# A change to a kernel

A Trainium2 kernel in Tile for eight cores. Each change is traced through the code before it is run; then its result is given, and at the end why.

## The inputs

From the reference program:

~~~python
kernel_name = 'mk_xattn_seq_d2_seqx_r4_cb2633'
~~~

The reference program's inputs, by name, type and shape, before any split over the cores:

~~~text
x: bfloat16 [32, 112, 512]
ctx_2048: bfloat16 [32, 375, 512]
mask_Bx1xSxS2_ff0: bfloat16 [32, 1, 112, 375]
L0_xattn_Wq: bfloat16 [512, 512]
L0_xattn_bq: bfloat16 [512]
L0_xattn_Wk: bfloat16 [512, 128]
L0_xattn_bk: bfloat16 [128]
L0_xattn_Wv: bfloat16 [512, 128]
L0_xattn_bv: bfloat16 [128]
L0_xattn_Wo: bfloat16 [512, 512]
L0_xattn_bo: bfloat16 [512]
L0_xattn_gamma: bfloat16 [512]
L0_xattn_beta: bfloat16 [512]
L1_xattn_Wq: bfloat16 [512, 512]
L1_xattn_bq: bfloat16 [512]
L1_xattn_Wk: bfloat16 [512, 128]
L1_xattn_bk: bfloat16 [128]
L1_xattn_Wv: bfloat16 [512, 128]
L1_xattn_bv: bfloat16 [128]
L1_xattn_Wo: bfloat16 [512, 512]
L1_xattn_bo: bfloat16 [512]
L1_xattn_gamma: bfloat16 [512]
L1_xattn_beta: bfloat16 [512]
~~~

## The kernel

This version passes the check below.

~~~python
from concourse import masks, mybir
B16 = mybir.dt.bfloat16
F32 = mybir.dt.float32
ALU = mybir.AluOpType
ACTF = mybir.ActivationFunctionType
ET = mybir.EngineType
NB, L, S, H = 4, 112, 375, 512
NC, SC = 3, 125
CSHIFT = 65.0
RMAX, RMIN = 3.4e29, 2.4e-36
MPOS, MLOW, MOFF = 1.0, -60.0, -200.0
EPS = 1e-6
R0 = 64
NG = 272
def input_shard_spec():
    return {
        "x": (("core_a", "core_b", "hbm"), None, None),
        "ctx_2048": (("core_a", "core_b", "hbm"), None, None),
        "mask_Bx1xSxS2_ff0": (("core_a", "core_b", "hbm"), None, None, None),
    }
def kernel(tc, ins, outs):
    nc = tc.nc
    out = outs[0]
    W = [{k: ins[f"L{l}_xattn_{k}"] for k in ("Wq", "bq", "Wk", "bk", "Wv", "bv", "Wo", "bo", "gamma", "beta")}
         for l in range(2)]
    with tc.sbuf_pool(name="res", bufs=1) as res:
        flag, kept = fast_path(tc, nc, ins, out, W, res)
        with tc.If(flag < 128 * NG, preferred_fallthrough_block=False):
            exact_path(tc, nc, ins, out, W, kept)
def fast_path(tc, nc, ins, out, W, res):
    x_d, ctx_d, mask_d = ins["x"], ins["ctx_2048"], ins["mask_Bx1xSxS2_ff0"]
    V, P, A, PE = nc.vector, nc.gpsimd, nc.scalar, nc.tensor
    with tc.sbuf_pool(name="fp", bufs=1) as fp, \
         tc.sbuf_pool(name="wk", bufs=2) as wk, \
         tc.sbuf_pool(name="pp", bufs=11) as ppool, \
         tc.psum_pool(name="ps_s", bufs=3) as ps_s, \
         tc.psum_pool(name="ps_m", bufs=2) as ps_m, \
         tc.manual_schedule(engines={ET.PE, ET.DVE, ET.Activation, ET.Pool}):
        ctx = [fp.tile([128, NC, H], B16, name=f"ctx{b}") for b in range(NB)]
        xin = [fp.tile([L, H], B16, name=f"xin{b}") for b in range(NB)]
        wq = [fp.tile([128, 4, H], B16, name=f"wq{l}") for l in range(2)]
        wqp = [res.tile([128, 4, 4, 128], B16, name=f"wqp{l}") for l in range(2)]
        wkk = [fp.tile([128, 4, 128], B16, name=f"wk{l}") for l in range(2)]
        wv = res.tile([128, 2, 4, 128], B16, name="wv")
        wo = [res.tile([128, 4, H], B16, name=f"wo{l}") for l in range(2)]
        brow = [fp.tile([5, 128], B16, name=f"brow{l}") for l in range(2)]
        mrow = fp.tile([NB, S], B16, name="mrow")
        vecs = {(k, l): res.tile([L, H], B16, name=f"{k}{l}b") for k in ("bo", "gamma", "beta") for l in range(2)}
        junk = fp.tile([128, 512], B16, name="junk")
        def wview(a):
            return a[:, :].rearrange("(k p) n -> p k n", p=128)
        def cview_w(a):
            return a[:, :].rearrange("(p k) n -> p k n", k=4)
        dq = nc.sync.dma_start
        cview = [ctx_d[b].rearrange("(c s) d -> s c d", s=SC) for b in range(NB)]
        dq(out=ctx[0][0:SC, 0, :], in_=cview[0][:, 0, :])
        A.dma_start(out=xin[0][:], in_=x_d[0])
        dq(out=wkk[0][:], in_=cview_w(W[0]["Wk"]))
        for i, q in ((0, A.dma_start), (1, dq)):
            q(out=wq[0][:, 2 * i:2 * i + 2, :], in_=wview(W[0]["Wq"])[:, 2 * i:2 * i + 2, :])
            if i == 0:
                A.dma_start(out=mrow[:], in_=mask_d[:, 0, 0, :])
        def load_b(l, q):
            q(out=brow[l][0:4, :].rearrange("j (g d) -> j g d", d=16),
              in_=W[l]["bq"][:].rearrange("(g j d) -> j g d", j=4, d=16))
            q(out=brow[l][4:5, :], in_=W[l]["bv"][:].unsqueeze(0))
        dq(out=ctx[0][0:SC, 1:3, :], in_=cview[0][:, 1:3, :])
        for l in range(2):
            dq(out=wv[:, l], in_=cview_w(W[l]["Wv"]))
        dq(out=ctx[1][0:SC], in_=cview[1])
        dq(out=xin[1][:], in_=x_d[1])
        def load_wo(l):
            v = W[l]["Wo"][:, :].rearrange("(g j d) n -> g d j n", j=4, d=16)
            for g in range(8):
                dq(out=wo[l][16 * g:16 * g + 16, :, :], in_=v[g])
        load_wo(0)
        for k in ("bo", "gamma", "beta"):
            dq(out=vecs[k, 0][:], in_=W[0][k][:].partition_broadcast(L))
        for b in (2, 3):
            dq(out=ctx[b][0:SC], in_=cview[b])
            dq(out=xin[b][:], in_=x_d[b])
            if b == 2:
                dq(out=wkk[1][:], in_=cview_w(W[1]["Wk"]))
        dq(out=wq[1][:], in_=wview(W[1]["Wq"]))
        load_wo(1)
        for k in ("bo", "gamma", "beta"):
            dq(out=vecs[k, 1][:], in_=W[1][k][:].partition_broadcast(L))
        V.memset(junk[:], 0.0)
        A.preload_act_table(ACTF.Exp)
        ident = res.tile([128, 128], B16, name="ident")
        masks.make_identity(nc, ident[:])
        for l in range(2):
            load_b(l, P.dma_start)
        eo = fp.tile([128, 2], F32, name="eo")
        ctxT = res.tile([128, 4, NB * NC, 128], B16, name="ctxT")
        K = res.tile([128, 2, NB, 2, NC, 128], B16, name="K")
        P.memset(ctxT[:, :, :, SC:128], 0.0)
        P.memset(K[:, :, :, :, :, SC:128].rearrange("p l b e c s -> p (l b e c) s"), 0.0)
        mhalf = res.tile([L, 1], F32, name="mhalf")
        P.memset(mhalf[:], -0.5)
        eps = fp.tile([L, 1], F32, name="eps")
        P.memset(eps[:], EPS)
        Vp = [fp.tile([SC, NC, 2, 8, 32], B16, name=f"Vp{b}") for b in range(NB)]
        Q = [[pl.tile([128, 4, L], B16, name=f"Q{l}{b}") for b in range(NB)] for l, pl in enumerate((res, fp))]
        resid = [[pl.tile([L, H], B16, name=f"r{l}{b}") for b in range(NB)] for l, pl in enumerate((res, fp))]
        x1 = [res.tile([L, H], B16, name=f"x1{b}") for b in range(NB)]
        O = [[fp.tile([128, 448], B16, name=f"O{b}") for b in range(NB)]] * 2
        Rc = fp.tile([128, 16, 16], F32, name="Rc")
        P.memset(Rc[:], 1.0)
        good = fp.tile([128, NG], B16, name="good")
        flj = fp.tile([1, NG], B16, name="flj")
        P.memset(good[:], 1.0)
        ones = res.tile([128, 1], B16, name="ones")
        P.memset(ones[:], 1.0)
        fl = res.tile([1, 1], F32, name="fl")
        fls = res.tile([1, 8, 1], F32, name="fls")
        fli = res.tile([1, 1], mybir.dt.int32, name="fli")
        bT = res.tile([128, 2, 5], F32, name="bT")
        bvT = [fp.tile([128, L], B16, name=f"bvT{l}") for l in range(2)]
        bobc = [res.tile([L, H], F32, name=f"bobc{l}") for l in range(2)]
        emb = fp.tile([SC, NC, NB], B16, name="emb")
        emf = fp.tile([SC, NC, NB], F32, name="emf")
        pieces = [(0, 0, L), (1, 0, L), (2, 0, L), (3, 0, R0), (3, R0, L - R0)]
        mine = [fp.tile([n, H], B16, name=f"mine{i}") for i, (_, _, n) in enumerate(pieces)]
        every = [fp.tile([n, 8, H], B16, name=f"every{i}") for i, (_, _, n) in enumerate(pieces)]
        wt = ps_m.tile([128, 448], F32, name="warm", tag="misc")
        for _ in range(5):
            PE.matmul(out=wt[:], lhsT=junk[:, 0:128], rhs=junk[:, 0:448], start=True, stop=True)
        idv = ident[:, :].rearrange("p (a e d) -> p a e d", e=2, d=16)
        for e in range(2):
            V.tensor_reduce(out=eo[:, e:e + 1], in_=idv[:, :, e, :], op=ALU.add, axis=mybir.AxisListType.XY)
        lowq = []
        def pop():
            if lowq:
                lowq.pop(0)()
        def flush():
            while lowq:
                pop()
        def mt(shape, dt, name):
            return ps_m.tile(shape, dt, name=name, tag="misc")
        def perm(l, j, eng, ks=slice(0, 4)):
            src = wq[l][:].rearrange("p k (g j d) -> p k g j d", j=4, d=16)[:, ks, :, j, :]
            dst = wqp[l][:].rearrange("p k j (g d) -> p k j g d", d=16)[:, ks, j, :, :]
            if eng is A:
                A.copy(out=dst, in_=src)
            else:
                eng.tensor_copy(out=dst, in_=src)
        def ctx_tr(m, b, c, i):
            for k in range(4):
                PE.transpose(out=m[:, i, k, 0:SC], in_=ctx[b][0:SC, c, :].rearrange("s (p k) -> s k p", k=4)[:, k, :],
                             identity=ident[0:SC, 0:SC])
        def t_T(b, cs):
            m = mt([128, len(cs), 4, 128], B16, "mct")
            for i, c in enumerate(cs):
                ctx_tr(m, b, c, i)
            V.tensor_copy(out=ctxT[:, :, b * NC + cs[0]:b * NC + cs[-1] + 1, 0:SC].rearrange("p k c s -> p c k s"),
                          in_=m[:, :, :, 0:SC])
            pop()
        def kmm(dst, l, b, c0, c1):
            for k in range(4):
                PE.matmul(out=dst, lhsT=wkk[l][:, k, :], rhs=ctxT[:, k, b * NC + c0:b * NC + c1, 0:SC],
                          start=(k == 0), stop=(k == 3))
        def t_K(l, b):
            m = mt([128, NC, SC], F32, "mk")
            kmm(m[:], l, b, 0, NC)
            ks = wk.tile([128, 1], F32, name="ks")
            kj = wk.tile([128, 75], F32, name="kj")
            V.tensor_scalar(out=kj[:], in0=m[:].rearrange("p c (a f) -> p (c a) f", f=5)[:, :, 2],
                            scalar1=1.0 / 75, scalar2=0.0, op0=ALU.mult, op1=ALU.add, accum_out=ks[:])
            pop()
            kc = wk.tile([128, NC, SC], B16, name="kc")
            V.tensor_scalar(out=kc[:], in0=m[:], scalar1=ks[:], scalar2=None, op0=ALU.subtract)
            pop()
            for e, eng in ((0, V), (1, V if (l, b) == (0, 1) else P)):
                eng.tensor_scalar(out=K[:, l, b, e, :, 0:SC], in0=kc[:], scalar1=eo[:, e:e + 1], scalar2=None,
                                  op0=ALU.mult)
        def t_V(b, l):
            m = mt([128, NC, 128], F32, "mv")
            for c in range(NC):
                for k in range(4):
                    PE.matmul(out=m[:, c], lhsT=ctxT[:, k, b * NC + c, :], rhs=wv[:, l, k, :],
                              start=(k == 0), stop=(k == 3))
            for c in range(NC):
                V.tensor_scalar(out=Vp[b][:, c, l, :, 0:16], in0=m[0:SC, c].rearrange("p (g d) -> p g d", d=16),
                                scalar1=emf[:, c, b:b + 1], scalar2=None, op0=ALU.mult)
                pop()
        def em_fill(b):
            for c in range(NC):
                P.tensor_copy(out=Vp[b][:, c, :, :, 16:32].rearrange("p l g d -> p (l g) d"),
                              in_=emb[:, c, b:b + 1].unsqueeze(2).to_broadcast([SC, 16, 16]))
        def x_tr(m, src):
            for k in range(4):
                PE.transpose(out=m[:, k, :], in_=src[:, 128 * k:128 * k + 128], identity=ident[0:L, 0:L])
        xts = {}
        def t_xT(l, b):
            m = mt([128, 4, L], B16, "mxt")
            x_tr(m, xin[b] if l == 0 else x1[b])
            xt = wk.tile([128, 4, L], B16, name="xt")
            V.tensor_copy(out=xt[:], in_=m[:])
            pop()
            xts[l, b] = xt
        def qmm(m, l, xt, j):
            for k in range(4):
                PE.matmul(out=m, lhsT=wqp[l][:, k, j, :], rhs=xt[:, k, :], start=(k == 0), stop=(k == 3))
        def qev(l, b, m, j0, j1):
            V.tensor_tensor(out=Q[l][b][:, j0:j1, :], in0=m,
                            in1=bT[:, l, j0:j1].unsqueeze(2).to_broadcast([128, j1 - j0, L]),
                            op=ALU.add)
        def t_Q(l, b):
            xt = xts.pop((l, b))
            m = mt([128, 4, L], F32, "mq")
            for j in range(4):
                qmm(m[:, j, :], l, xt, j)
            qev(l, b, m[:], 0, 4)
            pop()
        def t_BO(l):
            m = mt([L, H], F32, "mbo")
            for j in range(4):
                PE.matmul(out=m[:], lhsT=bvT[l][:], rhs=wo[l][:, j, :], start=(j == 0), stop=(j == 3))
            V.tensor_tensor(out=bobc[l][:], in0=m[:], in1=vecs["bo", l][:], op=ALU.add)
        def t_bT(l):
            mb = mt([128, 5], B16, "mb")
            PE.transpose(out=mb[:], in_=brow[l][:], identity=ident[0:5, 0:5])
            V.tensor_copy(out=bT[:, l, :], in_=mb[:])
            P.tensor_copy(out=bvT[l][:], in_=bT[:, l, 4:5].to_broadcast([128, L]))
        def t_resid0(b):
            P.tensor_tensor(out=resid[0][b][:], in0=xin[b][:], in1=bobc[0][:], op=ALU.add)
        def t_OP(l, b, r0, n, dst, last=False):
            flush()
            m = mt([n, H], F32, "mo")
            PE.matmul(out=m[:], lhsT=ident[0:L, r0:r0 + n], rhs=resid[l][b][:], start=True, stop=False)
            for j in range(4):
                if n == L:
                    lhsT = O[l][b][:, L * j:L * j + L]
                else:
                    o = 4 * r0 + n * j
                    lhsT = O[l][b][:, o:o + n]
                PE.matmul(out=m[:], lhsT=lhsT, rhs=wo[l][:, j, :], start=False, stop=(j == 3))
            if last == "centered":
                return ln_centered(m, n, dst)
            parts = ln_parts(m, l, n, dst, last)
            for p in parts:
                p()
        def ln_parts(m, l, n, dst, last):
            st = wk.tile([n, 6], F32, name="st")
            mv = wk.tile([n, 2], F32, name="mvv")
            rs = wk.tile([n, 1], F32, name="rs")
            t = wk.tile([n, H], F32, name="t")
            def ln0():
                V.bn_stats(out=st[:], in_=m[:])
            def ln1():
                V.bn_aggr(out=mv[:], in_=st[:])
                P.tensor_scalar(out=rs[:], in0=mv[:, 1:2], scalar1=EPS, scalar2=None, op0=ALU.add)
                P.tensor_tensor(out=rs[:], in0=rs[:], in1=mhalf[0:n], op=ALU.pow)
            def ln2():
                V.scalar_tensor_tensor(out=t[:], in0=m[:], scalar=mv[:, 0:1], in1=vecs["gamma", l][0:n, :],
                                       op0=ALU.subtract, op1=ALU.mult)
                if not last:
                    P.tensor_scalar(out=t[:], in0=t[:], scalar1=rs[:, 0:1], scalar2=None, op0=ALU.mult)
                    P.tensor_tensor(out=dst[:], in0=t[:], in1=vecs["beta", l][0:n, :], op=ALU.add)
            def ln3():
                V.scalar_tensor_tensor(out=dst[:], in0=t[:], scalar=rs[:, 0:1], in1=vecs["beta", l][0:n, :],
                                       op0=ALU.mult, op1=ALU.add)
            return [ln0, ln1, ln2] + ([ln3] if last else [])
        def wo_center(j):
            w = wo[1][:, j, :]
            wj = wk.tile([128, H], B16, name="wj")
            ws = wk.tile([128, 1], F32, name="ws")
            V.tensor_scalar(out=wj[:], in0=w, scalar1=1.0 / H, scalar2=0.0, op0=ALU.mult, op1=ALU.add,
                            accum_out=ws[:])
            P.tensor_scalar(out=w, in0=w, scalar1=ws[:], scalar2=None, op0=ALU.subtract)
        def resid_center():
            rf = wk.tile([L, H], F32, name="t")
            rsum = wk.tile([L, 1], F32, name="rsum")
            V.scalar_tensor_tensor(out=rf[:], in0=x1[3][:], scalar=1.0, in1=bobc[1][:], op0=ALU.mult, op1=ALU.add,
                                   accum_out=rsum[:])
            V.tensor_scalar(out=rsum[:], in0=rsum[:], scalar1=1.0 / H, scalar2=None, op0=ALU.mult)
            P.tensor_scalar(out=resid[1][3][:], in0=rf[:], scalar1=rsum[:], scalar2=None, op0=ALU.subtract)
        def ln_centered(m, n, dst):
            sq = wk.tile([n, H], B16, name="wj")
            ss = wk.tile([n, 1], F32, name="ss")
            sd = wk.tile([n, 1], F32, name="sd")
            rs = wk.tile([n, 1], F32, name="rs")
            t = wk.tile([n, H], F32, name="t")
            def a():
                A.activation(out=sq[:], in_=m[:], func=ACTF.Square, accum_out=ss[:])
                A.activation(out=sd[:], in_=ss[:], func=ACTF.Sqrt, scale=1.0 / H, bias=eps[0:n])
            def b():
                V.tensor_tensor(out=t[:], in0=m[:], in1=vecs["gamma", 1][0:n, :], op=ALU.mult)
            def c():
                V.reciprocal(out=rs[:], in_=sd[:])
                V.scalar_tensor_tensor(out=dst[:], in0=t[:], scalar=rs[:, 0:1], in1=vecs["beta", 1][0:n, :],
                                       op0=ALU.mult, op1=ALU.add)
            return a, b, c
        def t_resid1(b):
            P.tensor_tensor(out=resid[1][b][:], in0=x1[b][:], in1=bobc[1][:], op=ALU.add)
        units = [(l, b, h, c) for l in range(2) for b in range(NB) for h in range(2) for c in range(NC)]
        NU = len(units)
        pt = {}
        def width(g):
            l, b, h, _ = units[3 * g]
            if (l, b) != (1, 3):
                return 224
            return 4 * (R0 if h == 0 else L - R0)
        def scores(u):
            l, b, h, c = units[u]
            w = width(u // 3)
            sa = [ps_s.tile([128, 2, 512], F32, name="sc", tag="sc") for _ in range(2)]
            for _ in range(2 if 43 <= u < 45 else 0):
                PE.matmul(out=sa[0][:, 0, 0:448], lhsT=junk[:, 0:128], rhs=junk[:, 0:448], start=True, stop=True,
                          skip_group_check=True)
            for e in range(2):
                for r in range(4):
                    rows = slice(32 * r, 32 * r + 32)
                    if (l, b) == (1, 3):
                        rhs = Q[l][b][rows, :, R0 * h:R0 * h + w // 4]
                    else:
                        rhs = Q[l][b][rows, 2 * h:2 * h + 2, :]
                    PE.matmul(out=sa[r // 2][:, r % 2, w * e:w * e + w], lhsT=K[rows, l, b, e, c, :], rhs=rhs,
                              start=True, stop=True, tile_position=(32 * r, 0), skip_group_check=True)
            if u >= 45:
                for i in range(4):
                    PE.matmul(out=sa[i // 2][:, i % 2, 384:512], lhsT=junk[:, 0:128], rhs=junk[:, 0:128],
                              start=True, stop=True, skip_group_check=True)
            return sa
        def exps(u, sa):
            w = width(u // 3)
            pt[u] = []
            for i in range(2):
                p = ppool.tile([SC, 2, 512], B16, name="pt", tag="pt")
                A.activation(out=p[:, :, 0:2 * w], in_=sa[i][0:SC, :, 0:2 * w], func=ACTF.Exp, bias=-CSHIFT,
                             scale=0.25)
                pt[u].append(p)
        d1s = {}
        def av_part(g, t, c):
            l, b, h, _ = units[3 * g]
            w = width(g)
            p = pt.pop(3 * g + c)
            for e in range(2):
                for q in range(4):
                    PE.matmul(out=t[32 * q:32 * q + 32, w * e:w * e + w],
                              lhsT=Vp[b][:, c, l, 2 * q + e, :], rhs=p[q // 2][:, q % 2, w * e:w * e + w],
                              start=(c == 0 and e == 0), stop=(c == 2), tile_position=(0, 32 * q),
                              skip_group_check=True)
        def av_end(g, t):
            w = width(g)
            d1 = wk.tile([128, 512], F32, name="d1")
            V.transpose(out=d1[:, 0:2 * w], in_=t[:, 0:2 * w])
            d1s[g] = d1
        def av(g):
            t = mt([128, 512], F32, "nd")
            for c in range(NC):
                av_part(g, t, c)
            av_end(g, t)
        def norm(g):
            l, b, h, _ = units[3 * g]
            w = width(g)
            m = w // 32
            d1 = d1s.pop(g)[:, 0:2 * w].rearrange("p (e m k) -> p e m k", e=2, k=32)
            ot = wk.tile([128, 8, 2, 16], B16, name="ot")
            rc = Rc[:, g, 0:2 * m].rearrange("p (e m) -> p e m", e=2)
            o0 = 4 * R0 * h if (l, b) == (1, 3) else 224 * h
            lowq.extend([
                lambda: V.reciprocal(out=rc, in_=d1[:, :, :, 16]),
                lambda: V.tensor_tensor(out=ot[:, 0:m].rearrange("p m e d -> p e m d"), in0=d1[:, :, :, 0:16],
                                        in1=rc.unsqueeze(3).to_broadcast([128, 2, m, 16]), op=ALU.mult),
                lambda: V.transpose(out=O[l][b][:, o0:o0 + w], in_=ot[:, 0:m].rearrange("p m e d -> p (m e d)")),
            ])
        mrows = {}
        def ld_mask(b):
            mrows[b] = [wk.tile([L - 1, S], B16, name=f"mrow{i}") for i in range(2)]
            for i in range(2):
                dq(out=mrows[b][i][:], in_=mask_d[b, 0, i:i + L - 1, :])
        def ck_mask(b):
            e = wk.tile([L - 1, S], B16, name="meq")
            n = wk.tile([L - 1, 1], F32, name="meqn")
            up, dn = mrows.pop(b)
            V.scalar_tensor_tensor(out=e[:], in0=up[:], scalar=1.0, in1=dn[:], op0=ALU.mult, op1=ALU.is_equal,
                                   accum_out=n[:])
            V.tensor_scalar(out=good[0:L - 1, 256 + b:257 + b], in0=n[:], scalar1=float(S), scalar2=None,
                            op0=ALU.is_equal)
        def ck_row():
            m = mt([SC, NC, NB], B16, "mrt")
            for c in range(NC):
                PE.transpose(out=m[:, c, :], in_=mrow[:, SC * c:SC * c + SC], identity=ident[0:4, 0:4])
            e = wk.tile([SC, NC, NB], F32, name="mre")
            V.tensor_scalar(out=e[:], in0=m[:], scalar1=MOFF, scalar2=None, op0=ALU.is_le)
            V.scalar_tensor_tensor(out=e[:], in0=m[:], scalar=MLOW, in1=e[:], op0=ALU.is_ge, op1=ALU.max)
            V.scalar_tensor_tensor(out=good[0:SC, 260:272].rearrange("p (c b) -> p c b", b=NB), in0=m[:],
                                   scalar=MPOS, in1=e[:], op0=ALU.is_le, op1=ALU.mult)
        def ck_rc(g0, g1):
            src = Rc[:, g0:g1, :].rearrange("p g r -> p (g r)")
            n = 16 * (g1 - g0)
            cl = wk.tile([128, n], F32, name=f"cl{g0}")
            V.tensor_scalar(out=cl[:], in0=src, scalar1=RMIN, scalar2=None, op0=ALU.is_ge)
            V.scalar_tensor_tensor(out=good[:, 16 * g0:16 * g1], in0=src, scalar=RMAX, in1=cl[:], op0=ALU.is_le,
                                   op1=ALU.mult)
        bg = {i: [] for i in range(NU + 1)}
        bg[1] += [(t_V, 0, 0), (em_fill, 1)]
        bg[2] += [(t_T, 1, (0, 1)), (t_xT, 0, 1)]
        bg[3] += [(t_T, 1, (2,)), (t_Q, 0, 1)]
        bg[4] += [(t_K, 0, 1)]
        bg[5] += [(t_xT, 0, 2), (t_V, 1, 0)]
        bg[8] += [(t_BO, 0)] + [(t_resid0, b) for b in range(NB)]
        bg[9] += [(t_bT, 1)]
        for b in range(1, 8):
            o, l = 6 * b, b // 4
            nl, nb = (b + 1) // 4, (b + 1) % 4
            ml, mb_ = (b + 2) // 4, (b + 2) % 4
            pl, pb = (b - 1) // 4, (b - 1) % 4
            if b < 7:
                if nl == 0:
                    bg[o] += [(t_T, nb, (0, 1))]
                    bg[o + 1] += [(t_T, nb, (2,))]
                    bg[o + 2] += [(em_fill, nb)]
                bg[o + 1] += [(t_Q, nl, nb)]
                bg[o + 2] += [(t_K, nl, nb)]
                bg[o + 5] += [(t_V, nb, nl)]
                if b < 6:
                    bg[o + 3] += [(t_xT, ml, mb_)]
            if pl == 0:
                bg[o + 4] += [(t_OP, pl, pb, 0, L, x1[pb])]
            else:
                bg[o + {6: 4, 7: 2}.get(b, 4)] += [(t_OP, pl, pb, 0, L, mine[pb], b >= 6)]
            if l == 1 and b < 7:
                bg[(27, 31, 37)[b - 4]] += [(t_resid1, b - 4)]
        bg[26] += [(t_BO, 1)]
        for j in range(4):
            bg[8 + j] += [(perm, 1, j, P)]
        for b in range(NB):
            bg[(20, 23, 26, 30)[b]] += [(ld_mask, b)]
            bg[(25, 29, 31, 37)[b]] += [(ck_mask, b)]
            bg[(11, 17, 19, 23)[b]] += [(wo_center, b)]
        bg[35] += [(resid_center,)]
        bg[19] += [(ck_row,)]
        bg[41] += [(ck_rc, 0, 13)]
        sends = {35: 0, 41: 1, 44: 2}
        def warm(n):
            for _ in range(n):
                PE.matmul(out=wt[:], lhsT=junk[:, 0:128], rhs=junk[:, 0:448], start=True, stop=True)
        def keep_warm(n):
            t = mt([128, 448], F32, "kw")
            for _ in range(n):
                PE.matmul(out=t[:], lhsT=junk[:, 0:128], rhs=junk[:, 0:448], start=True, stop=True)
        def add_zero(t, w, n):
            for _ in range(n):
                PE.matmul(out=t[:, 0:w], lhsT=junk[:, 0:128], rhs=junk[:, 0:w], start=False, stop=False,
                          skip_group_check=True)
        pm = ps_s.tile([128, 2, 4, 256], B16, name="p0", tag="sc")
        pk = ps_s.tile([128, 2, 512], F32, name="p1", tag="sc")
        px = ps_s.tile([128, 2, 4, 256], B16, name="p2", tag="sc")
        ctx_tr(pm, 0, 0, 0)
        V.tensor_copy(out=ctxT[:, :, 0, 0:SC], in_=pm[:, 0, :, 0:SC])
        for k in range(4):
            PE.transpose(out=px[:, 0, k, 0:L], in_=xin[0][:, 128 * k:128 * k + 128], identity=ident[0:L, 0:L])
        xt0 = wk.tile([128, 4, L], B16, name="xt")
        V.tensor_copy(out=xt0[:], in_=px[:, 0, :, 0:L])
        kmm(pk[:, 0, 0:SC], 0, 0, 0, 1)
        for j in range(2):
            perm(0, j, V, slice(0, 2))
        ks0 = wk.tile([128, 1], F32, name="ks")
        kj0 = wk.tile([128, 75], F32, name="kj")
        V.tensor_scalar(out=kj0[:, 0:25], in0=pk[:, 0, 0:SC].rearrange("p (a f) -> p a f", f=5)[:, :, 2],
                        scalar1=1.0 / 25, scalar2=0.0, op0=ALU.mult, op1=ALU.add, accum_out=ks0[:])
        def kev0(c, src):
            V.scalar_tensor_tensor(out=K[:, 0, 0, :, c, 0:SC], in0=src.unsqueeze(1).to_broadcast([128, 2, SC]),
                                   scalar=ks0[:], in1=eo[:].unsqueeze(2).to_broadcast([128, 2, SC]),
                                   op0=ALU.subtract, op1=ALU.mult)
        mb = px[:, 1, 0, 0:5]
        PE.transpose(out=mb, in_=brow[0][:], identity=ident[0:5, 0:5])
        V.tensor_copy(out=bT[:, 0, :], in_=mb)
        warm(3)
        kev0(0, pk[:, 0, 0:SC])
        perm(0, 0, V, slice(2, 4))
        perm(0, 1, A, slice(2, 4))
        pq = ps_s.tile([128, 2, 512], F32, name="p3", tag="sc")
        for ks in ((0, 1), (2, 3)):
            for j in range(2):
                for k in ks:
                    PE.matmul(out=pq[:, 0, L * j:L * j + L], lhsT=wqp[0][:, k, j], rhs=xt0[:, k, :],
                              start=(k == 0 and j == 0), stop=(k == 3), skip_group_check=True)
        mm = mt([SC, NC, 4], B16, "mm")
        for c in range(NC):
            PE.transpose(out=mm[:, c, :], in_=mrow[:, SC * c:SC * c + SC], identity=ident[0:4, 0:4])
        A.activation(out=emb[:], in_=mm[:], func=ACTF.Exp)
        qev(0, 0, pq[:, 0, 0:2 * L].rearrange("p (j l) -> p j l", l=L), 0, 2)
        mc1 = mt([128, 1, 4, 128], B16, "mct")
        ctx_tr(mc1, 0, 1, 0)
        V.tensor_copy(out=ctxT[:, :, 1, 0:SC], in_=mc1[:, 0, :, 0:SC])
        sa = scores(0)
        exps(0, sa)
        mk1 = mt([128, SC], F32, "mk1")
        kmm(mk1[:], 0, 0, 1, 2)
        mc2 = mt([128, 1, 4, 128], B16, "mct")
        ctx_tr(mc2, 0, 2, 0)
        kev0(1, mk1[:])
        V.tensor_copy(out=ctxT[:, :, 2, 0:SC], in_=mc2[:, 0, :, 0:SC])
        V.tensor_copy(out=emf[:], in_=emb[:])
        em_fill(0)
        perm(0, 2, P)
        perm(0, 3, P)
        def t_K02():
            mk2 = mt([128, SC], F32, "mk2")
            kmm(mk2[:], 0, 0, 2, 3)
            kev0(2, mk2[:])
        def t_Q0b():
            m = mt([128, 2, L], F32, "mq0")
            for j in range(2):
                qmm(m[:, j, :], 0, xt0, 2 + j)
            qev(0, 0, m[:], 2, 4)
            P.tensor_copy(out=bvT[0][:], in_=bT[:, 0, 4:5].to_broadcast([128, L]))
        bg[0] = [(t_K02,), (t_Q0b,)]
        groups = [list(range(8))]
        parts = [(0, 0, L), (1, 0, L), (2, 0, 64), (2, 64, L), (3, 0, R0), (4, 0, L - R0)]
        with tc.collective(replica_groups=groups, shared_outs=[e[:] for e in every] + [fls[:]], sems=7) as cc:
            sems = cc.sems
            def send(i):
                for k, (j, p0, p1) in enumerate(parts):
                    if j == i:
                        cc.remote_dma_broadcast_einops(every[i][p0:p1], mine[i][p0:p1], remote_sem=sems[k],
                                                       repeat="R p f -> S p R f")
            for u in range(NU):
                if u == 45:
                    av_part(14, nd14, 2)
                    av_end(14, nd14)
                nxt = sa46 if u == 45 else scores(u + 1) if u + 1 < NU else None
                if u > 0:
                    exps(u, sa)
                sa = nxt
                if u % 3 == 0 and u > 0:
                    if u != 45:
                        av(u // 3 - 1)
                    norm(u // 3 - 1)
                for t in bg[u]:
                    t[0](*t[1:])
                if u % 3 == 2:
                    flush()
                if u in sends:
                    send(sends[u])
                if u == 43:
                    nd14 = mt([128, 512], F32, "nd")
                    av_part(14, nd14, 0)
                    av_part(14, nd14, 1)
                if u == 44:
                    sa46 = scores(46)
                if u == 46:
                    ndl = mt([128, 512], F32, "nd")
                    av_part(15, ndl, 0)
                if u == 45:
                    flush()
                if u == 47:
                    A.preload_act_table(ACTF.Sqrt)
                    av_part(15, ndl, 1)
            av_part(15, ndl, 2)
            sq0, t0, fin0 = t_OP(1, 3, 0, R0, mine[3], "centered")
            sq0()
            av_end(15, ndl)
            norm(15)
            flush()
            ck_rc(13, 16)
            t0()
            sq1, t1, fin1 = t_OP(1, 3, R0, L - R0, mine[4], "centered")
            mg = ps_s.tile([128, 2, 512], F32, name="mg", tag="sc")
            PE.matmul(out=mg[0:1, 0, 0:NG], lhsT=ones[:], rhs=good[:], start=True, stop=True)
            fin0()
            send(3)
            sq1()
            A.activation(out=flj[:], in_=mg[0:1, 0, 0:NG], func=ACTF.Identity, accum_out=fl[:])
            cc.remote_dma_broadcast_einops(fls[:], fl[:], remote_sem=sems[6], repeat="R p f -> S p R f")
            t1()
            fin1()
            send(4)
            for k, (i, p0, p1) in enumerate(parts):
                cc.wait_inc(sems[k], 16, acquire=[every[i][p0:p1]])
            cc.wait_inc(sems[6], 16, acquire=[fls[:]])
            V.tensor_reduce(out=fli[:], in_=fls[:], op=ALU.min, axis=mybir.AxisListType.XY)
        ov = out.rearrange("(r b) l d -> b l r d", b=NB)
        for i, p0, p1 in parts:
            b, r0, _ = pieces[i]
            dq(out=ov[b][r0 + p0:r0 + p1], in_=every[i][p0:p1])
        flag = nc.values_load(fli[0:1, 0:1], min_val=0, max_val=128 * NG)
    kept = dict(ctxT=ctxT, K=K, Q0=Q[0], wqp=wqp, wv=wv, wo=wo, bT=bT, bobc=bobc, vecs=vecs, resid0=resid[0], x1=x1,
                ident=ident, mhalf=mhalf)
    return flag, kept
def exact_path(tc, nc, ins, out, W, k):
    V, P, A, PE = nc.vector, nc.gpsimd, nc.scalar, nc.tensor
    ident, wo, vecs = k["ident"], k["wo"], k["vecs"]
    mask_d = ins["mask_Bx1xSxS2_ff0"]
    with tc.sbuf_pool(name="xr", bufs=1) as xr, \
         tc.sbuf_pool(name="xw", bufs=2) as xw, \
         tc.psum_pool(name="xs", bufs=2) as xs, \
         tc.psum_pool(name="xm", bufs=2) as xm:
        yo = [xr.tile([L, H], B16, name=f"yo{b}") for b in range(NB)]
        ev = [xr.tile([L, 8, H], B16, name=f"ev{b}") for b in range(NB)]
        for l in range(2):
            for b in range(NB):
                mk = xw.tile([L, S], B16, name="xmask")
                nc.gpsimd.dma_start(out=mk[:], in_=mask_d[b, 0])
                if l == 0:
                    q = k["Q0"][b]
                else:
                    tp = xm.tile([128, 4, L], B16, name="xtp", tag="xm")
                    for i in range(4):
                        PE.transpose(out=tp[:, i, :], in_=k["x1"][b][:, 128 * i:128 * i + 128],
                                     identity=ident[0:L, 0:L])
                    xt = xw.tile([128, 4, L], B16, name="xxt")
                    V.tensor_copy(out=xt[:], in_=tp[:])
                    mq = xm.tile([128, 4, L], F32, name="xmq", tag="xm")
                    for j in range(4):
                        for i in range(4):
                            PE.matmul(out=mq[:, j, :], lhsT=k["wqp"][1][:, i, j, :], rhs=xt[:, i, :],
                                      start=(i == 0), stop=(i == 3))
                    q = xw.tile([128, 4, L], B16, name="xq")
                    V.tensor_tensor(out=q[:], in0=mq[:], in1=k["bT"][:, 1, 0:4].unsqueeze(2).to_broadcast([128, 4, L]),
                                    op=ALU.add)
                vm = xm.tile([128, NC, 128], F32, name="xvm", tag="xm")
                for c in range(NC):
                    for i in range(4):
                        PE.matmul(out=vm[:, c], lhsT=k["ctxT"][:, i, b * NC + c, :], rhs=k["wv"][:, l, i, :],
                                  start=(i == 0), stop=(i == 3))
                v = xw.tile([SC, NC, 128], B16, name="xv")
                V.tensor_copy(out=v[:], in_=vm[0:SC])
                o = xw.tile([L, 4, 8, 16], B16, name="xo")
                for g in range(8):
                    r, e = g // 2, g % 2
                    rows = slice(32 * r, 32 * r + 32)
                    for j in range(4):
                        sp = xs.tile([L, NC, SC], F32, name="xsp", tag="sp")
                        PE.matmul(out=sp[:], lhsT=q[rows, j, :], rhs=k["K"][rows, l, b, e, :, 0:SC],
                                  start=True, stop=True, tile_position=(32 * r, 0))
                        sc = xw.tile([L, S], F32, name="xsc")
                        V.scalar_tensor_tensor(out=sc[:], in0=sp[:].rearrange("p c s -> p (c s)"), scalar=0.25,
                                               in1=mk[:], op0=ALU.mult, op1=ALU.add)
                        mx = xw.tile([L, 1], F32, name="xmx")
                        V.tensor_reduce(out=mx[:], in_=sc[:], op=ALU.max, axis=mybir.AxisListType.X)
                        V.tensor_scalar(out=sc[:], in0=sc[:], scalar1=mx[:], scalar2=None, op0=ALU.subtract)
                        p = xw.tile([L, S], B16, name="xp")
                        dn = xw.tile([L, 1], F32, name="xdn")
                        A.activation(out=p[:], in_=sc[:], func=ACTF.Exp, accum_out=dn[:])
                        V.reciprocal(out=dn[:], in_=dn[:])
                        pT = xm.tile([SC, NC, L], B16, name="xpT", tag="xm")
                        for c in range(NC):
                            PE.transpose(out=pT[:, c, :], in_=p[:, SC * c:SC * c + SC], identity=ident[0:L, 0:L])
                        pt = xw.tile([SC, NC, L], B16, name="xpt")
                        V.tensor_copy(out=pt[:], in_=pT[:])
                        om = xs.tile([L, 16], F32, name="xom", tag="om")
                        for c in range(NC):
                            PE.matmul(out=om[:], lhsT=pt[:, c, :], rhs=v[:, c, 16 * g:16 * g + 16],
                                      start=(c == 0), stop=(c == NC - 1))
                        V.tensor_scalar(out=o[:, j, g, :], in0=om[:], scalar1=dn[:], scalar2=None, op0=ALU.mult)
                oT = xm.tile([128, 4, L], B16, name="xoT", tag="xm")
                for j in range(4):
                    PE.transpose(out=oT[:, j, :], in_=o[:, j].rearrange("p g d -> p (g d)"), identity=ident[0:L, 0:L])
                os = xw.tile([128, 4, L], B16, name="xos")
                V.tensor_copy(out=os[:], in_=oT[:])
                rs_ = k["resid0"][b]
                if l == 1:
                    rs_ = xw.tile([L, H], B16, name="xrs")
                    V.tensor_tensor(out=rs_[:], in0=k["x1"][b][:], in1=k["bobc"][1][:], op=ALU.add)
                y = xm.tile([L, H], F32, name="xy", tag="xm")
                PE.matmul(out=y[:], lhsT=ident[0:L, 0:L], rhs=rs_[:], start=True, stop=False)
                for j in range(4):
                    PE.matmul(out=y[:], lhsT=os[:, j, :], rhs=wo[l][:, j, :], start=False, stop=(j == 3))
                st = xw.tile([L, 6], F32, name="xst")
                mv = xw.tile([L, 2], F32, name="xmv")
                rv = xw.tile([L, 1], F32, name="xrv")
                t = xw.tile([L, H], F32, name="xt")
                V.bn_stats(out=st[:], in_=y[:])
                V.bn_aggr(out=mv[:], in_=st[:])
                P.tensor_scalar(out=rv[:], in0=mv[:, 1:2], scalar1=EPS, scalar2=None, op0=ALU.add)
                P.tensor_tensor(out=rv[:], in0=rv[:], in1=k["mhalf"][0:L], op=ALU.pow)
                V.scalar_tensor_tensor(out=t[:], in0=y[:], scalar=mv[:, 0:1], in1=vecs["gamma", l][:],
                                       op0=ALU.subtract, op1=ALU.mult)
                V.scalar_tensor_tensor(out=(k["x1"][b] if l == 0 else yo[b])[:], in0=t[:], scalar=rv[:, 0:1],
                                       in1=vecs["beta", l][:], op0=ALU.mult, op1=ALU.add)
        with tc.collective(replica_groups=[list(range(8))], shared_outs=[e[:] for e in ev], sems=NB) as cc:
            for b in range(NB):
                cc.remote_dma_broadcast_einops(ev[b][:], yo[b][:], remote_sem=cc.sems[b], repeat="R p f -> S p R f")
            for b in range(NB):
                cc.wait_inc(cc.sems[b], 16, acquire=[ev[b][:]])
        ov = out.rearrange("(r b) l d -> b l r d", b=NB)
        for b in range(NB):
            nc.gpsimd.dma_start(out=ov[b], in_=ev[b][:])
~~~

## The check

Each version is built for the chip and then run in the instruction-level simulator with its race detector on. The run must end, and the outputs must be finite and agree with the reference within bounds. A version can fail by a data race, a semaphore race, a deadlock, NaN or inf, wrong values, a read of memory that it has not written, or a refusal by the build. The simulator fills memory that was never written with NaN and refuses most reads of bytes that still belong to an earlier tile. Tile gives a tile its slot at its first write; tiles of one tag take their slots in the order in which the code first writes them, while other ready work may be reordered; a deadlock over slots is found when the kernel is built.

## Change 1, to the kernel above

~~~diff
--- before.py
+++ after.py
@@ -168,22 +168,20 @@
             V.tensor_scalar(out=kj[:], in0=m[:].rearrange("p c (a f) -> p (c a) f", f=5)[:, :, 2],
                             scalar1=1.0 / 75, scalar2=0.0, op0=ALU.mult, op1=ALU.add, accum_out=ks[:])
             pop()
-            kc = wk.tile([128, NC, SC], B16, name="kc")
-            V.tensor_scalar(out=kc[:], in0=m[:], scalar1=ks[:], scalar2=None, op0=ALU.subtract)
+            V.scalar_tensor_tensor(out=K[:, l, b, :, :, 0:SC],
+                                   in0=m[:].unsqueeze(1).to_broadcast([128, 2, NC, SC]), scalar=ks[:],
+                                   in1=eo[:].unsqueeze(2).unsqueeze(3).to_broadcast([128, 2, NC, SC]),
+                                   op0=ALU.subtract, op1=ALU.mult)
             pop()
-            for e, eng in ((0, V), (1, V if (l, b) == (0, 1) else P)):
-                eng.tensor_scalar(out=K[:, l, b, e, :, 0:SC], in0=kc[:], scalar1=eo[:, e:e + 1], scalar2=None,
-                                  op0=ALU.mult)
         def t_V(b, l):
             m = mt([128, NC, 128], F32, "mv")
             for c in range(NC):
                 for k in range(4):
                     PE.matmul(out=m[:, c], lhsT=ctxT[:, k, b * NC + c, :], rhs=wv[:, l, k, :],
                               start=(k == 0), stop=(k == 3))
-            for c in range(NC):
-                V.tensor_scalar(out=Vp[b][:, c, l, :, 0:16], in0=m[0:SC, c].rearrange("p (g d) -> p g d", d=16),
-                                scalar1=emf[:, c, b:b + 1], scalar2=None, op0=ALU.mult)
-                pop()
+            V.tensor_tensor(out=Vp[b][:, :, l, :, 0:16], in0=m[0:SC].rearrange("p c (g d) -> p c g d", d=16),
+                            in1=emf[:, :, b].unsqueeze(2).unsqueeze(3).to_broadcast([SC, NC, 8, 16]), op=ALU.mult)
+            pop()
         def em_fill(b):
             for c in range(NC):
                 P.tensor_copy(out=Vp[b][:, c, :, :, 16:32].rearrange("p l g d -> p (l g) d"),
@@ -396,10 +394,10 @@
             V.scalar_tensor_tensor(out=good[:, 16 * g0:16 * g1], in0=src, scalar=RMAX, in1=cl[:], op0=ALU.is_le,
                                    op1=ALU.mult)
         bg = {i: [] for i in range(NU + 1)}
-        bg[1] += [(t_V, 0, 0), (em_fill, 1)]
-        bg[2] += [(t_T, 1, (0, 1)), (t_xT, 0, 1)]
-        bg[3] += [(t_T, 1, (2,)), (t_Q, 0, 1)]
-        bg[4] += [(t_K, 0, 1)]
+        bg[1] += [(t_V, 0, 0), (t_T, 1, (0, 1)), (em_fill, 1)]
+        bg[2] += [(t_T, 1, (2,)), (t_xT, 0, 1)]
+        bg[3] += [(t_K, 0, 1)]
+        bg[4] += [(t_Q, 0, 1)]
         bg[5] += [(t_xT, 0, 2), (t_V, 1, 0)]
         bg[8] += [(t_BO, 0)] + [(t_resid0, b) for b in range(NB)]
         bg[9] += [(t_bT, 1)]
~~~

### Trace

1. The diff, hunk by hunk.
 - `t_K`: drops tile `kc` (tag `kc`, pool `wk`) and three ops (one V subtract, two multiplies on V or P). Adds one `V.scalar_tensor_tensor` that writes `K[:, l, b, :, :, 0:SC]` from PSUM `m`, scalar `ks`, in1 a broadcast of `eo`. Two `pop()` calls remain.
 - `t_V`: three `V.tensor_scalar` with scalar `emf[:, c, b:b+1]` become one `V.tensor_tensor` with in1 a broadcast of `emf[:, :, b]`. Three `pop()` become one.
 - `bg[1..4]`: `t_T(1,(0,1))` moves from slot 2 to 1, `t_T(1,(2,))` from 3 to 2, `t_K(0,1)` from 4 to 3, `t_Q(0,1)` from 3 to 4. `t_xT(0,1)` stays in 2.

2. Are the shapes of the new `t_K` op consistent? `K` is `[128, 2, NB, 2, NC, 128]`; `K[:, l, b, :, :, 0:SC]` is `[128, 2, 3, 125]`. `m` is `[128, 3, 125]`; `unsqueeze(1)` gives `[128,1,3,125]`, broadcast to `[128,2,3,125]`. `eo` is `[128, 2]`; `unsqueeze(2).unsqueeze(3)` gives `[128,2,1,1]`, broadcast to the same shape. All three agree. The access has a partition dim plus three free dims. For the output, strides are 384, 128, 1 elements: the e and c dims merge (3 x 128 = 384) into `[128,6],[1,125]`. For `m`, c and s merge: `[0,2],[1,375]`. For `eo`: `[1,2],[0,375]`. None needs more than partition plus three free dims.

3. Is an operand form with three free dims legal on this instruction? The Trainium skill's scalar-operand page names `s3s3d3_tt` as three 3-D patterns for a two-tensor layout. Does 3-D cover the partition dim, or is it three free dims? The passing code answers with its own operands. `norm` runs `V.tensor_tensor` with `out=ot[:, 0:m].rearrange("p m e d -> p e m d")`, whose free dims are e (stride 16), m (stride 32), d (stride 1): three free dims that do not merge in e,m order. in1 there is `rc.unsqueeze(3).to_broadcast([128, 2, m, 16])`. So a `tensor_tensor` with three free dims is accepted. For `scalar_tensor_tensor`, `kev0` uses `[128, 2, SC]`, two free dims, with a step-0 broadcast of PSUM and of `eo`. The new one has three written dims, reducible to two in each operand, though the three different reductions are not jointly the same shape. The nearest accepted form on that instruction is `kev0`; three written dims on it is the point left to the builder.

4. Operand memory for `t_K`: in0 PSUM, in1 SBUF, scalar SBUF `[128,1]` F32, output SBUF bf16. Only one tensor input is in PSUM, which the PSUM page of the Trainium skill requires. SBUF starts are all partition 0. This is `kev0`'s arrangement.

5. The new `t_V` op. Output `Vp[b][:, :, l, :, 0:16]`: `Vp` is `[SC, NC, 2, 8, 32]`, so the slice is `[125, 3, 8, 16]` with strides 512, 32, 1: three free dims, none merging. in0 `m[0:SC]` is `[125, 3, 128]`, split to `[125,3,8,16]`, contiguous. in1 `emf[:, :, b]` is `[125, 3]` at stride 4, widened to `[125,3,1,1]` and broadcast to `[125,3,8,16]`. Shapes agree. Three free dims on `V.tensor_tensor` is the form of `norm`. in0 PSUM, in1 SBUF F32, output bf16. The result is `m * emf`, the same product in FP32 before the cast.

6. Do the values of `t_K` change? Formerly `kc` was rounded to bf16, then multiplied by `eo`. Is `eo` 0/1? It sums identity columns of one parity, so each partition gets 1 or 0. The new form computes (m - ks) * eo with one rounding to bf16; multiplying by 1 or 0 keeps the same bits as the old route. Values are unchanged.

7. Who reads K, and which engine ordered it? `scores` reads `K[rows, l, b, e, c, :]`, all 128 columns. Columns 125..127 were zeroed by `P.memset` and the new write stops at `SC`. For e=1 the producer moves from P to V. Tile tracks the access and inserts the semaphore; `manual_schedule` fixes engine order rather than waits, as the many unsynchronised cross-engine lines of the kernel show.

8. Does moving the tasks break a first-write-before-read? Slot 1: `t_V(0,0)` reads `ctxT` blocks 0..2, written in the prologue (block 2 by the `mc2` copy), `wv`, and `emf` written before the loop. `t_T(1,(0,1))` reads `ctx[1]`, loaded by DMA, and writes blocks 3, 4. Slot 2: `t_T(1,(2,))` writes block 5; `t_xT(0,1)` reads `xin[1]`. Slot 3: `t_K(0,1)` reads blocks 3..5 and `wkk[0]`: all written. Slot 4: `t_Q(0,1)` pops `xts[0,1]`, set in slot 2, and reads `wqp[0]` for j 0..3, with 2 and 3 permuted by P before the loop. The dictionary entry exists.

9. When are K(0,1) and Q[0][1] first read? Batch 1 begins at unit 6. `scores(6)` is emitted at u=5, before that slot's `bg[5]`. Slots 3 and 4 come earlier, so both are emitted first. Then `t_V(1,0)` in slot 5 precedes `av(2)`, emitted at u=9. `em_fill(1)` stays in slot 1.

10. Tag `misc` has two PSUM slots. Could the new order deadlock? Sequence: u=1 `mv`, `mct`; u=2 `mct`, `mxt`; u=3 `nd` from `av(0)`, then `mk`; u=4 `mq`; u=5 `mxt`, `mv`. Each tile is written by PE and drained on V in its own task, before the next task's first write two tiles later. At u=3 `av(0)` writes `nd`, V transposes it in `av_end`, then `mk` is drained by `kj` and the new op. PE runs ahead by two tiles; V's queue order matches allocation order. No V op ahead of a drain needs a later PE write. `wt` is not reused after the prologue warmups.

11. Could the `xt` ring (tag `xt`, bufs 2) cycle? `xt0` takes one slot and is last read by `t_Q0b` at u=0. `t_xT(0,1)` takes the second at u=2. `t_xT(0,2)` at u=5 takes `xt0`'s slot, already released. `t_Q(0,1)` at u=4 comes before it anyway.

12. Removed `pop()` calls: does `lowq` still drain before its readers? `t_V` now pops once. `lowq` gets three closures per `norm` at u%3==0, and u%3==2 calls `flush()`; `t_OP` flushes before reading `O`. At u=9, `norm(2)` adds three; `bg[10]` holds `t_OP(0,0)` at o+4 = 10, which flushes first. At the tail, `norm(15)` is followed by `flush()`, and `ck_rc(0,13)` at slot 41 sits after `norm(12)` from u=39; `bg[41]` runs before the flush at the end of u=41.

13. Does that leave `ck_rc(0,13)` reading `Rc[:, 12]` before its reciprocal? At u=39 `norm(12)` queues three. `t_OP(1,2,...)` for b=7 sits at slot 44, and `t_V` has no task past slot 41 (b=6 puts `t_V(3,1)` at 36+5=41). Slot 41 holds `t_V(3,1)` first, and `ck_rc` was appended afterwards. `t_K(1,3)` sits at slot 38 and `t_Q(1,3)` at 37, before u=39. So between u=39 and `ck_rc`, pops come only from `t_V(3,1)`: formerly three, now one. That one pop issues `V.reciprocal(out=rc...)`, the first closure, so `Rc[:,12]` is written before `ck_rc` reads it. The other two closures are flushed at the end of u=41.

14. Weighing. Every moved task keeps producer before consumer, the slot rings cycle in order, and the lost pops leave the reciprocal ahead of `ck_rc`. The riskiest new access is the `scalar_tensor_tensor` over three free dims; its operands each merge to two, and the `norm` product with unmergeable dims shows the three-free-dim form in use on the sister instruction. A build refusal on that operand is the remaining risk. The forecast is a pass.

Verdict before the run: it passes the check (chance of passing: 81 in 100).

### Result

The version was refused by the build.

~~~text
AssertionError: scalar_tensor_tensor: in1 lowers to [[2, 128], [1, 2], [0, 3], [0, 125]], which has 3 free dimensions of more than one element; the compiler back end takes at most two besides the partition dimension (contiguous dimensions merge: slice or rearrange the operand so that they do, or issue one scalar_tensor_tensor per outer index) (the compiler back end: "ScalarTensorTensor instruction requires 2D or 3D inputs")
~~~

## Trying a fix

The build refuses the new `V.scalar_tensor_tensor` in `t_K`. Its `in1`, `eo[:].unsqueeze(2).unsqueeze(3).to_broadcast([128, 2, NC, SC])`, lowers to `[[2, 128], [1, 2], [0, 3], [0, 125]]`. After the partition pair come the parity step and two broadcast steps of 0, for `NC` = 3 and `SC` = 125. The builder leaves these two separate, so three free dimensions remain where this instruction takes two. The other operands fit: `m` has a contiguous 375, and in `K` the parity step 384 equals 3 * 128. `norm` proves three free dimensions for `tensor_tensor` only. A repair must remove one dimension of `in1` and still keep the fused subtract and multiply. Issuing it once per parity keeps all three shapes `[128, NC, SC]`; flattening only the inputs would leave `K`, whose rows are 128 apart, in another shape.

~~~diff
--- before.py
+++ after.py
@@ -169,8 +169,8 @@
                             scalar1=1.0 / 75, scalar2=0.0, op0=ALU.mult, op1=ALU.add, accum_out=ks[:])
             pop()
-            V.scalar_tensor_tensor(out=K[:, l, b, :, :, 0:SC],
-                                   in0=m[:].unsqueeze(1).to_broadcast([128, 2, NC, SC]), scalar=ks[:],
-                                   in1=eo[:].unsqueeze(2).unsqueeze(3).to_broadcast([128, 2, NC, SC]),
-                                   op0=ALU.subtract, op1=ALU.mult)
+            for e in range(2):
+                V.scalar_tensor_tensor(out=K[:, l, b, e, :, 0:SC], in0=m[:], scalar=ks[:],
+                                       in1=eo[:, e:e + 1].unsqueeze(2).to_broadcast([128, NC, SC]),
+                                       op0=ALU.subtract, op1=ALU.mult)
             pop()
         def t_V(b, l):
~~~

With `e` fixed, `in1` has only the free counts 3 and 125, and `K` and `m` have no more, so the limit of two is met. Both instructions read `m` on V before its slot passes on, and no tile is added. The remaining risk is the `tensor_tensor` in `t_V`, whose output and `in1` have three free dimensions, a count that `norm` already uses. The moved tasks keep their producers first, so a pass is likely. Chance of passing: 88 in 100.

The patched version passed the check.

The patched version passed, which confirms that the two-dimensional `in1` is accepted, and with it the `tensor_tensor` in `t_V` and the moved tasks, though no run tested those hunks alone. It was not run on a chip. The patch cures the fault. It gives up the single instruction for both parities; the dropped `kc` and the fused subtract and multiply stay. The printed code shows no other place to mend.

## Why change 1 failed

The build's message gives the rule that decides the case: a `scalar_tensor_tensor` operand may have at most two free dimensions of more than one element, counted after merging, and two adjacent broadcast steps of 0 were not merged here. Before the change, `t_K` took `eo[:, e:e + 1]` as the pointer scalar of a `tensor_scalar`, one parity at a time, so no such broadcast operand arose.

On a chip. The build refuses this version, so no program exists and nothing reaches a chip.

The trace in hindsight. Step 2 assumed that `eo` reduces to `[1,2],[0,375]`. It merged two broadcast dims of step 0, which the build does not do for this operand. Step 3 repeated the error with "reducible to two in each operand", then asked the right question and left it "to the builder", leaning on `norm`, whose three free dims are on `tensor_tensor`, another instruction. Step 14 repeated both as the ground for a pass, though it named a build refusal as the remaining risk.

The printed code gave a warning: every `scalar_tensor_tensor` in the kernel before the change writes at most two free dims, `kev0` with `[128, 2, SC]` and `ck_row` with `p c b` among them. The exact limit and the treatment of the step-0 dims became plain with the message.

Step 13 is right that the reciprocal precedes `ck_rc` but wrong about why. It overlooked `t_OP(1, 1)` in slot 40, whose `flush()` issues all three closures of `norm(12)`, so none is left for the pop of `t_V(3, 1)` or for the flush at the end of u=41. Step 7's move from P to V holds for every call of `t_K` except (0, 1), whose e=1 multiply was already on V. In the patched version all these writes stay on V.

To carry over. When `scalar_tensor_tensor` calls are fused over an outer index, count the free dims of more than one element that each operand keeps after its contiguous dims merge, against two, and do not count on two adjacent broadcast dims of step 0 to merge; a form accepted on `tensor_tensor` is no evidence for this instruction.
